# A change to a kernel

A Trainium2 kernel in raw Bass. Each change is traced through the code before it is run; then its result is given, and at the end why.

## The inputs

From the reference program:

~~~python
kernel_name = 'mk_flamingo_gated_d1_seqx_r4_4e4fe0'
~~~

The reference program's inputs, by name, type and shape:

~~~text
x: float32 [2, 1024, 256]
ctx_768: float32 [2, 64, 192]
g_xattn: float32 [1]
g_ffn: float32 [1]
L0_xattn_g_x: float32 [256]
L0_xattn_b_x: float32 [256]
L0_xattn_g_c: float32 [192]
L0_xattn_b_c: float32 [192]
L0_xattn_Wq: float32 [256, 1024]
L0_xattn_Wk: float32 [192, 1024]
L0_xattn_Wv: float32 [192, 1024]
L0_xattn_Wo: float32 [1024, 256]
L0_ffn_router_w: float32 [256, 8]
L0_ffn_router_b: float32 [8]
L0_ffn_w1: float32 [8, 256, 512]
L0_ffn_b1: float32 [8, 512]
L0_ffn_w2: float32 [8, 512, 256]
L0_ffn_b2: float32 [8, 256]
L0_ffn_sw1: float32 [2, 256, 512]
L0_ffn_sb1: float32 [2, 512]
L0_ffn_sw2: float32 [2, 512, 256]
L0_ffn_sb2: float32 [2, 256]
~~~

## The kernel

This version passes the check below. Parts that the changes do not touch are left out, as marked.

~~~python
import numpy as np
import concourse.bass as bass
from concourse import mybir
from contextlib import ExitStack
F32 = mybir.dt.float32
F32R = mybir.dt.float32r
I32 = mybir.dt.int32
U32 = mybir.dt.uint32
ALU = mybir.AluOpType
ACT = mybir.ActivationFunctionType
AX = mybir.AxisListType
P = 128
BATCH, SEQ, D = 2, 1024, 256
TOK = BATCH * SEQ
NT = TOK // P
TPB = SEQ // P
KD = D // P
# ... lines 18 to 21 left out
E, S, HID = 8, 2, 512
HC = HID // P
SHC = S * HC
TOPK = 2
SLOT_TILES = TOK * TOPK // P + E - 1
SLOTS = SLOT_TILES * P
SUB = 256
TPS = SUB // P
NSUB = TOK // SUB
EARLY = 6
PAIRS = SHC // 2
# ... lines 33 to 37 left out
GROUPS = ((0, 4), (4, 8), (8, NT))
RANK_TILES = NT // 2
RANKED = (slice(0, RANK_TILES), slice(RANK_TILES, NT))
LEAD = 4
# ... lines 42 to 47 left out
def build(nc, x, ctx, g_xattn, g_ffn, g_x, b_x, g_c, b_c, Wq, Wk, Wv, Wo,
          router_w, router_b, w1, b1, w2, b2, sw1, sb1, sw2, sb2, out):
    st = ExitStack()
    with st:
        def sb(name, shape, dt=F32):
            return st.enter_context(nc.sbuf_tensor(name, shape, dt))
        def sem(name):
            return st.enter_context(nc.semaphore(name))
        psum = st.enter_context(nc.psum_tensor("psum", [P, 8 * BANK], F32))
        bank = [psum[:, i * BANK:(i + 1) * BANK] for i in range(8)]
# ... lines 58 to 60 left out
        HT_WORDS, W_WORDS, SW_WORDS = SHC * SUB, E * HC * D, S * KD * HID
        AT_X = 0
        AT_COLS = AT_X + NT * D
        AT_Y = AT_COLS + 2 * KD * SUB
        AT_YT = AT_Y + 2 * KC * INNER
        AT_W = AT_YT + KD * TOK
        AT_SW = AT_W + 2 * W_WORDS
        AT_STEP = AT_SW + 4 * SW_WORDS
# ... lines 69 to 82 left out
        yT = at_words("yT", [P, NT, KD, P], AT_YT)
# ... lines 84 to 88 left out
        w2_raw = at_words("w2_raw", [P, E, HC, D], AT_W2)
        w2_s = split("w2", [P, E, HC, D], AT_W2_HI, AT_W2)
# ... lines 91 to 93 left out
        sw2_s = [v[:, SW_WORDS:].rearrange("p (m n) -> p m n", m=SHC) for v in sw_s]
# ... lines 95 to 98 left out
        def row_of(word, specs):
            got = []
            for name, shape, dt in specs:
                got.append(at_words(name, shape, word, dt))
                word += int(np.prod(shape[1:]))
                word = -(-word // 8) * 8
            return got, word
        (ctx_sb, cn, cnT, kbd, wqT), end = row_of(AT_W + 2 * A_WORDS, [
            ("ctx_sb", [P, CDIM], F32), ("cn", [P, CDIM], F32), ("cnT", [P, KC, P], F32),
            ("kbd", [P, NPAIR, BATCH, P], F32), ("wqT", [P, NPAIR, KD, P], F32)])
# ... lines 109 to 116 left out
        PADT, PADE = RANK_TILES // 2, E // 2
# ... lines 118 to 140 left out
        run_t, run_e = ((run_a0, run_a1), (run_b0, run_b1)), (run_e0, run_e1)
# ... lines 142 to 146 left out
        early = shared_buffers("early", AT_COLS, AT_STEP)
        SUB_WORDS = 2 * KD * SUB + 4 * SUB + 2 * HT_WORDS
        late = shared_buffers("late", AT_W + W_WORDS, AT_W + W_WORDS + 2 * KD * SUB)
        final = shared_buffers("final", AT_W + W_WORDS + SUB_WORDS, AT_W2)
# ... lines 151 to 160 stand in the diff
        sb1_col = vec_col[:, 0:SHC]
        gx_col, bx_col = (vec_col[:, SHC + i * KD:SHC + (i + 1) * KD] for i in range(2))
        gc_col, bc_col = (cvec_col[:, i * KC:(i + 1) * KC] for i in range(2))
        b1_col = vec_col[:, NVEC - E * HC:]
# ... lines 165 to 183 left out
        ld_ctx, ld_cvec, ld_k, ld_v, ld_o, ld_small, ld_gate, ld_b2 = (
            sem(n) for n in ("ld_ctx", "ld_cvec", "ld_k", "ld_v", "ld_o", "ld_small", "ld_gate", "ld_b2"))
        NX, NQ = 4, 2
        ld_q = [sem(f"ld_q{i}") for i in range(NQ)]
        ld_x = [sem(f"ld_x{i}") for i in range(NX)]
        ld_sw, ld_w1, ld_w2 = (sem(n) for n in ("ld_sw", "ld_w1", "ld_w2"))
        consts, consts_a, counters, zeros_ready, names_filled, rows_zeroed, b2_hi, b2_ready = (
            sem(n) for n in ("consts", "consts_a", "counters", "zeros_ready", "names_filled", "rows_zeroed", "b2_hi",
                             "b2_ready"))
        cst_ready, cmv_ready, cve_ready, crc_ready, cn_ready, cnt_psum, cnt_ready = (
            sem(n) for n in ("cst_ready", "cmv_ready", "cve_ready", "crc_ready", "cn_ready", "cnt_psum", "cnt_ready"))
        kv_zeroed, cvec_psum, cvec_ready, vec_psum, vec_ready, kv_psum, kv_ready, wqt_psum, wqt_ready = (
            sem(n) for n in ("kv_zeroed", "cvec_psum", "cvec_ready", "vec_psum", "vec_ready", "kv_psum", "kv_ready",
                             "wqt_psum", "wqt_ready"))
        wqt_act = sem("wqt_act")
        fold_psum, fold_hi, fold_lo, vw_psum, vw_hi, vw_lo = (
            sem(n) for n in ("fold_psum", "fold_hi", "fold_lo", "vw_psum", "vw_hi", "vw_lo"))
        st1_ready, mv1_ready, r1_step, r1_ready, tg_ready, htg_ready = (
            sem(n) for n in ("st1_ready", "mv1_ready", "r1_step", "r1_ready", "tg_ready", "htg_ready"))
        z_ready, zt_psum, xn_raw_ready, xn_hi_ready, xn_ready, s_psum, max_ready, sub_ready, exp_ready = (
            sem(n) for n in ("z_ready", "zt_psum", "xn_raw_ready", "xn_hi_ready", "xn_ready", "s_psum", "max_ready",
                             "sub_ready", "exp_ready"))
        half_ready, sum_ready, rcp_ready, p_ready, pt_psum, pt_hi_ready, pt_lo_ready, o_psum = (
            sem(n) for n in ("half_ready", "sum_ready", "rcp_ready", "p_ready", "pt_psum", "pt_hi_ready", "pt_lo_ready",
                             "o_psum"))
        x1_ready, st2_ready, mv2_ready, ve2_ready, r2_ready, y_ready = (
            sem(n) for n in ("x1_ready", "st2_ready", "mv2_ready", "ve2_ready", "r2_ready", "y_ready"))
# ... lines 211 to 221 stand in the diff
        names_ready, weights_kept, scattered = sem("names_ready"), sem("weights_kept"), sem("scattered")
        pair_summed, summed = sem("pair_summed"), sem("summed")
        table_loaded = [sem(f"table_loaded{i}") for i in range(IN_FLIGHT)]
        got = [sem(f"got{i}") for i in range(NT // GROUP_OUT)]
        xsl_loaded = [sem(f"xsl_loaded{i}") for i in range(2)]
        xt_psum, xt_hi, xt_lo, b1_ready, h_psum, h_ready, ht_psum, ht_raw, ht_hi, ht_lo, ye_psum, ye_ready = (
            sem(n) for n in ("xt_psum", "xt_hi", "xt_lo", "b1_ready", "h_psum", "h_ready", "ht_psum", "ht_raw", "ht_hi",
                             "ht_lo", "ye_psum", "ye_ready"))
        y_stored = [sem(f"y_stored{i}") for i in range(2)]
        bias_psum = sem("bias_psum")
        out_ready, out_stored = sem("out_ready"), sem("out_stored")
# ... lines 233 to 243 left out
        LOOP0, LOOP1 = LEAD, NT - LEAD
# ... lines 245 to 254 left out
        def attention(eng, step, before={}):
            for i in range(STEPS.start, LOOP0):
                if i in before:
                    before[i]()
                step(i, i % 2, lambda t: 0 <= t < NT, i)
            with eng.Fori(0, (LOOP1 - LOOP0) // TOGETHER) as j:
                for u in range(TOGETHER):
                    step(LOOP0 + u + j * TOGETHER, u % 2, lambda t: True, None)
            for i in range(LOOP1, STEPS.stop):
                if i in before:
                    before[i]()
                step(i, i % 2, lambda t: 0 <= t < NT, i)
        SW_PIECES = LOOP1 - LOOP0
        SW_PIECE = 2 * SW_WORDS // SW_PIECES
        SPLIT = 2
# ... lines 270 to 283 stand in the diff
        ROUTED1 = SLOT_TILES - 2
        UNROLL = 8
        assert (ROUTED1 - ROUTED0) % UNROLL == 0 and UNROLL % IN_FLIGHT == 0
# ... lines 287 to 291 left out
        def routed(eng, step, before={}):
# ... lines 293 to 311 left out
        def _(sp):
# ... lines 313 to 347 left out
            sp.wait_ge(pos_ready, TOPK * len(RANKED))
            sp.wait_ge(names_filled, 16)
            sp.dma_start(w2_raw[:, :, :, :], w2.rearrange("e (m p) n -> p e m n", p=P)).then_inc(ld_w2, 16)
# ... lines 351 to 378 left out
        def _(pool):
# ... lines 380 to 405 left out
            def twice_first(n_group):
                first, end = GROUPS[n_group]
                g, n = slice(first, end), n_group * 6
                pool.wait_ge(mv1_ready, end)
                nc.gpsimd.tensor_scalar(ve1[:, g], mv1[:, g, 1], EPS, None, ALU.add).then_inc(r1_step, 1)
# ... lines 411 to 414 left out
            def twice_last(n_group):
                first, end = GROUPS[n_group]
# ... lines 417 to 420 left out
                nc.gpsimd.tensor_scalar(rq[:, g], rq[:, g], EPS, None, ALU.add).then_inc(r1_step, 1)
# ... lines 422 to 425 left out
            def twice(n_group):
                twice_first(n_group)
                twice_last(n_group)
            def beside_last():
# ... lines 430 to 432 left out
            def step(i, par, has, fixed):
# ... lines 434 to 440 left out
                if has(i - 1):
                    pool.wait_ge(mv2_ready, i)
                    nc.gpsimd.tensor_tensor(ve2[:, q:q + 1], mv2[:, q, 1:2], eps_col[:, :], ALU.add).then_inc(ve2_ready, 1)
# ... lines 444 to 454 left out
                def split_columns():
                    if has(i + 3):
                        pool.wait_ge(xn_hi_ready, i + 4)
                        nc.gpsimd.tensor_tensor(xn_lo[:, q, :, :], xn_raw[:, q, :, :], xn_hi[:, q, :, :].bitcast(F32),
                                                ALU.subtract).then_inc(xn_ready, 1)
# ... lines 460 to 467 left out
                if fixed == -1:
                    twice_last(2)
                if fixed is None:
                    piece = bass.ds((i - LOOP0) * SW_PIECE, SW_PIECE)
# ... lines 472 to 478 stand in the diff
                                        cols_h[:, :, :, :].bitcast(F32), ALU.subtract).then_inc(cols_ready, 1)
            turns = [(n, k, t) for n in range(len(RANKED)) for k in range(TOPK) for t in range(NT)[RANKED[n]]]
            def name(first, end):
                for n, k, t in turns[first:end]:
                    pool.wait_ge(pos_ready, n * TOPK + k + 1)
                    if (n, k, t) == turns[0]:
                        pool.wait_ge(names_filled, 16)
                        pool.wait_ge(names_ready, 2 * TOPK)
# ... lines 487 to 506 stand in the diff
                    pool.wait_ge(xt_psum, s - 1)
                nc.gpsimd.indirect_dma_start(xsl[:, s % 2, :], None, y_rows,
                                             bass.IndirectOffsetOnAxis(ap=table[:, s, 0:1].bitcast(I32), axis=0)
                                             ).then_inc(xsl_loaded[s % 2], 16)
            def scatter(s):
                pool.wait_ge(ye_ready, s + 1)
                nc.gpsimd.indirect_dma_start(y_tok, bass.IndirectOffsetOnAxis(ap=table[:, s, 1:2].bitcast(I32), axis=0),
# ... lines 514 to 527 stand in the diff
                if s >= 3:
                    scatter(s - 3)
            for s in range(SLOT_TILES - 3, SLOT_TILES):
                scatter(s)
        @block.scalar
        def _(act):
# ... lines 534 to 589 left out
            def step(i, par, has, fixed):
# ... lines 591 to 633 left out
                if fixed is None:
                    act.wait_ge(ld_sw, 32)
                    piece = bass.ds((i - LOOP0) * SW_PIECE, SW_PIECE)
                    nc.scalar.activation(sw_s[0][:, piece], sw_raw[:, piece], ACT.Copy).then_inc(sw_hi_ready, 1)
            def columns(c, buffers):
                nc.scalar.activation(buffers[0][0][:, :, :, :], yT[:, bass.ds(c * TPS, TPS), :, :], ACT.Copy
                                     ).then_inc(cols_hi, 1)
            def w1_copy(e):
                if e == 0:
                    act.wait_ge(ld_w1, 16)
                nc.scalar.activation(w1_s[0][:, e, :, :], w1_raw[:, e, :, :], ACT.Copy).then_inc(w1_hi_ready, 1)
            W2_FREE = {1: 0, 2: 0, 3: 0, 4: 0, 5: 2, 6: 4, 7: 6, 0: 6}
            def w2_copy(e):
                if e == W2_SPLIT[0]:
                    act.wait_ge(ld_w2, 16)
# ... lines 649 to 658 stand in the diff
                        last = nc.scalar.activation(stage[:, j % 2, u, :], bank[2 + j][:, u * SUB:(u + 1) * SUB], ACT.Gelu,
                                                    bias=sb1_col[:, 2 * j + u:2 * j + u + 1])
# ... lines 661 to 668 stand in the diff
            def warm_gelu():
                nc.scalar.activation(warm[:, :], minus_half[:, 0:1], ACT.Gelu)
# ... lines 671 to 682 stand in the diff
            columns(1, early)
            exponent(1)
            warm_gelu()
            def copies(c):
                return ([lambda e=e: w1_copy(e) for e in W1_HI.get(c, ())]
# ... lines 688 to 696 stand in the diff
                nc.scalar.activation(xsT_hi[:, :, :], bank[par][:, 0:D].rearrange("p (k n) -> p k n", k=KD), ACT.Copy
                                     ).then_inc(xt_hi, 1)
            def output(s, par):
# ... lines 700 to 704 left out
            def step(s, par, u):
# ... lines 706 to 716 left out
                for m in range(HC):
                    last = nc.scalar.activation(hr[:, m, :], bank[4 + par][:, m * P:(m + 1) * P], ACT.Gelu,
                                                bias=b1_cur[:, par, m:m + 1])
# ... lines 720 to 726 stand in the diff
            columns(LAST, final)
            output(SLOT_TILES - 1, (SLOT_TILES - 1) % 2)
            shared(EARLY, late)
            shared(LAST, final)
        @block.tensor
        def _(pe):
# ... lines 733 to 768 left out
            def fold(half):
                for n in FOLD_HALVES[half]:
                    if n in WQ_DVE:
                        pe.wait_ge(wqt_ready, WQ_DVE.index(n) + 1)
                    if n in WQ_ACT:
                        pe.wait_ge(wqt_act, WQ_ACT.index(n) + 1)
# ... lines 775 to 807 left out
            def step(i, par, has, fixed):
# ... lines 809 to 892 left out
            def hidden(c, buffers, pairs=range(PAIRS)):
                (cols_h, cols_l), _, _ = buffers
                pe.wait_ge(cols_ready, c + 1)
                for j in pairs:
                    if not peeled(c) or c >= 1:
                        pe.wait_ge(sh_raw, (c - 1) * PAIRS + (j + 1))
                    for u in range(2):
                        s, hc = (2 * j + u) // HC, (2 * j + u) % HC
                        n = 0
                        for w_part, x_part in ((sw1_s[0], cols_h), (sw1_s[1], cols_h), (sw1_s[0], cols_l)):
                            for k in range(KD):
                                last = nc.tensor.matmul(bank[2 + j][:, u * SUB:(u + 1) * SUB],
                                                        w_part[:, s, k, hc * P:(hc + 1) * P], x_part[:, :, k, :],
                                                        start=(n == 0), stop=(n == 3 * KD - 1))
                                n += 1
                    last.then_inc(sh_psum, 1)
# ... lines 909 to 921 left out
            def project(c, buffers, with_bias=True, with_later=False, middle=None, acc=ACC, bias=None):
                _, _, (hT_h, hT_l) = buffers
                def products(j, h_part, w_parts, start=False, stop=False):
                    for t in range(TPS):
                        for m in (2 * j, 2 * j + 1):
                            for w_part in w_parts:
                                last = nc.tensor.matmul(bank[acc + t][:, 0:D], h_part[:, m, t * P:(t + 1) * P],
                                                        w_part[:, m, :],
                                                        start=start and m == 2 * j and w_part is w_parts[0],
# ... lines 931 to 944 stand in the diff
                            nc.tensor.matmul(bank[acc + t][:, 0:D], bias_w[:, slot, t * P:(t + 1) * P], bias_rows[:, :],
                                             start=False, stop=False)
                        if with_later:
                            later_biases(c)
# ... lines 949 to 954 stand in the diff
                fold(0)
                fold(1)
            COUNTS = RANK_TILES * E
            def count_choices(n, ahead, totals):
                pe.wait_ge(chosen_ready, n + 1)
                group = chosen[:, RANKED[n], :].rearrange("p t e -> p (t e)")
                nc.tensor.matmul(ahead, before[:, :], group, start=True, stop=True)
                nc.tensor.matmul(totals, ones[:, :], group, start=True, stop=True).then_inc(count_psum, 1)
# ... lines 963 to 974 stand in the diff
            project(1, early, with_bias=False)
            def shared_step(c, buffers, with_later=False, middle=None):
                hidden(c, buffers, HALVES[0])
                bias_columns(c, 2 if with_later else 1)
# ... lines 979 to 1003 left out
            def step(s, par, u):
# ... lines 1005 to 1015 left out
                if not peeled(s) or s + 1 < SLOT_TILES:
                    fetch(s + 1, u + 1)
# ... lines 1018 to 1025 stand in the diff
                if not peeled(s) or s >= 2:
                    pe.wait_ge(ht_raw, s - 1)
                for m in range(HC):
                    last = nc.tensor.transpose(bank[4 + par][:, m * P:(m + 1) * P], hs[:, m * P:(m + 1) * P], ident[:, :])
# ... lines 1030 to 1033 left out
            pe.wait_ge(w1_ready, E)
            pe.wait_ge(sh_raw, EARLY * PAIRS)
# ... lines 1036 to 1044 left out
            pe.wait_ge(sh_raw, LAST * PAIRS + TPS)
            project(LAST, final, acc=LAST_ACC, bias=(EARLY, 1))
        @block.vector
        def _(dve):
# ... lines 1049 to 1058 left out
            def rank_tables():
                for r in (*run_t[0], *run_t[1], *run_e):
                    nc.vector.memset(r[:, :, :] if len(r.shape) == 3 else r[:, :], 0.0).then_inc(tables_ready, 1)
                dve.wait_ge(counters, 4)
                nc.vector.tensor_copy(iota_e[:, :], iota_e_i[:, :]).then_inc(tables_ready, 1)
                nc.vector.tensor_copy(iota_tile[:, :], iota_tile_i[:, :]).then_inc(tables_ready, 1)
                nc.vector.tensor_copy(iota_slot[:, :], iota_slot_i[:, :]).then_inc(tables_ready, 1)
                dve.wait_ge(tables_ready, TABLES - 1)
                nc.vector.tensor_scalar(first_row[:, :], iota_e[:, :], float(TOK), None, ALU.mult).then_inc(tables_ready, 1)
# ... lines 1068 to 1083 left out
            def fold_rest(half):
                for n in FOLD_HALVES[half]:
# ... lines 1086 to 1089 left out
                    nc.vector.tensor_tensor(part[1], bank[FOLD_BANK + n % 4].rearrange("p (c b n) -> p c b n", c=2, b=BATCH),
                                            part[0].bitcast(F32), ALU.subtract).then_inc(fold_lo, 1)
# ... lines 1092 to 1095 left out
            def values_rest(pieces):
                for n in pieces:
# ... lines 1098 to 1100 left out
                    nc.vector.tensor_tensor(VW[1][:, b, c:c + 2, :], bank[VW_BANKS[n]].rearrange("p (c n) -> p c n", c=2),
                                            VW[0][:, b, c:c + 2, :].bitcast(F32), ALU.subtract).then_inc(vw_lo, 1)
            def small_things():
# ... lines 1104 to 1112 left out
            def step(i, par, has, fixed):
# ... lines 1114 to 1122 left out
                if has(i + 4):
# ... lines 1124 to 1130 left out
                    nc.vector.tensor_scalar(zbuf[:, par, :], xs_all[:, at(t), :].rearrange("p a d -> p (a d)"),
                                            mv1[:, at(t), 0:1].rearrange("p a d -> p (a d)"), r1[:, at(t)],
                                            ALU.subtract, ALU.mult).then_inc(z_ready, 1)
# ... lines 1134 to 1139 left out
                    nc.vector.bn_aggr(mv2[:, q, :], st2[:, q, :]).then_inc(mv2_ready, 1)
                if has(i):
                    dve.wait_ge(pt_psum, i * 2 + 2)
# ... lines 1143 to 1148 stand in the diff
                    alone()
                    dve.wait_ge(half_ready, i + 2)
                    nc.vector.tensor_reduce(sm[:, q, :], half_sum[:, :, :], AX.X, ALU.add).then_inc(sum_ready, 1)
# ... lines 1152 to 1169 left out
                if has(i - 2):
# ... lines 1171 to 1173 left out
                    nc.vector.tensor_tensor(lg[:, par, :], bank[0][:, 0:E], rb_bc[:, :], ALU.add).then_inc(l_ready, 1)
# ... lines 1175 to 1177 left out
                if has(i + 2):
# ... lines 1179 to 1181 left out
                    nc.vector.tensor_tensor(Eb[par][:, :, :], scores, mx[:, par, :].unsqueeze(2).broadcast_to([P, H, CTX]),
                                            ALU.subtract).then_inc(sub_ready, 1)
# ... lines 1184 to 1188 left out
            dve.wait_ge(r1_ready, 1)
            count = [0]
            def link(ins):
# ... lines 1192 to 1197 stand in the diff
                    dve.wait_ge(tables_ready, TABLES)
                dve.wait_ge(top_kept, 2 * (n + 1) * RANK_TILES)
                nc.vector.tensor_tensor(dif[:, g], val[:, g, 1], val[:, g, 0], ALU.subtract).then_inc(dif_ready, 1)
                for k in range(TOPK):
                    link(nc.vector.tensor_tensor(oh[:, k, g, :], iota_e[:, :].unsqueeze(1).broadcast_to([P, RANK_TILES, E]),
                                                 idx[:, g, k].unsqueeze(2).broadcast_to([P, RANK_TILES, E]), ALU.is_equal))
                nc.vector.tensor_tensor(chosen[:, g, :], oh[:, 0, g, :], oh[:, 1, g, :], ALU.add).then_inc(chosen_ready, 1)
            def weigh(n):
                g = RANKED[n]
                dve.wait_ge(ex_ready, n + 1)
                link(nc.vector.tensor_scalar(den[:, g], ex[:, g], 1.0, None, ALU.add))
                link(nc.vector.reciprocal(prob[:, 0, g], den[:, g]))
                link(nc.vector.tensor_tensor(prob[:, 1, g], ex[:, g], prob[:, 0, g], ALU.mult))
                if n == 0:
# ... lines 1212 to 1229 stand in the diff
                                                 runs[a][:, PADT - d:PADT + RANK_TILES - d, :], ALU.add))
                    a, d = 1 - a, 2 * d
                assert a == 1
                dve.wait_ge(rank_read, n + 1)
                link(nc.vector.tensor_tensor(place[:, g, :], place[:, g, :], runs[a][:, PADT:, :], ALU.add))
            def position(n, k):
                g = RANKED[n]
                link(nc.vector.tensor_tensor(picked[:, k, g, :], oh[:, k, g, :], place[:, g, :], ALU.mult))
# ... lines 1238 to 1262 stand in the diff
                        comb_cur[:, n, :, :].rearrange("p t (n e) -> p t n e", n=COPIES)[:, :, :, 0:BIAS_ROWS],
                        comb[:, bass.ds(b * TPS, TPS), :].unsqueeze(2).broadcast_to([P, TPS, COPIES, BIAS_ROWS]))
                last.then_inc(comb_ready, 1)
            def bias_split(c, steps=1):
# ... lines 1267 to 1271 left out
                nc.vector.tensor_tensor(part, src[GAP:2 * GAP], part.bitcast(F32), ALU.subtract).then_inc(cur_ready, 1)
            def add_shared(c, t, done):
                dve.wait_ge(acc_psum, c * TPS + (t + 1))
                row = xs_all[:, at(c * TPS + t), :].rearrange("p a d -> p (a d)")
                nc.vector.scalar_tensor_tensor(row, bank[6 + t][:, 0:D], half_tg[:, 0:1], row, ALU.mult, ALU.add
                                               ).then_inc(done, 1)
            def add_later(c):
                dve.wait_ge(bias_psum, c - DELAY + 1)
                for t in range(TPS):
# ... lines 1281 to 1294 stand in the diff
            link(nc.vector.tensor_reduce(tiles_e[:, :], full_tile[:, :, :], AX.X, ALU.add))
            link(nc.vector.tensor_copy(run_e[0][:, PADE:], tiles_e[:, :]))
            f, d = 0, 1
            while d < E:
                link(nc.vector.tensor_tensor(run_e[1 - f][:, PADE:], run_e[f][:, PADE:], run_e[f][:, PADE - d:PADE + E - d],
# ... lines 1300 to 1315 stand in the diff
            link(nc.vector.tensor_reduce(moved_f[:, :], moved[:, :, :], AX.X, ALU.add))
            link(nc.vector.tensor_tensor(moved_f[:, :], moved_f[:, :], iota_slot[:, :], ALU.add))
            nc.vector.tensor_copy(name_tile[:, :], moved_f[:, :]).then_inc(routed_all, 1)
            dve.wait_ge(routed_all, 1)
            for t in range(TPS):
                add_shared(1, t, acc_free)
# ... lines 1322 to 1337 stand in the diff
                    add_later(c)
            def rests(c):
                return ([lambda e=e: w1_rest(e) for e in W1_LO.get(c, ())]
                        + [lambda e=e: w2_rest(e) for e in W2_LO.get(c, ())])
            def add_step(c):
# ... lines 1343 to 1355 stand in the diff
            bias_weights(EARLY, LAST)
            def turned(s, par):
                dve.wait_ge(xt_hi, s + 1)
                nc.vector.tensor_tensor(xsT_lo[:, :, :], bank[par][:, 0:D].rearrange("p (k n) -> p k n", k=KD),
                                        xsT_hi[:, :, :].bitcast(F32), ALU.subtract).then_inc(xt_lo, 1)
# ... lines 1361 to 1364 left out
            def step(s, par, u):
                if not peeled(s) or s >= 2:
                    dve.wait_ge(ht_raw, s - 1)
                nc.vector.tensor_copy(b1_cur[:, par, :], b1_col[:, bass.ds(expert(u) * HC, HC)]).then_inc(b1_ready, 1)
                dve.wait_ge(h_psum, s + 1)
                nc.vector.tensor_copy(hs[:, :], bank[2 + par][:, :]).then_inc(h_ready, 1)
# ... lines 1371 to 1384 left out
            def add_got(n):
                g = GROUPS_OUT[n]
                dve.wait_ge(got[g], 16 * TOPK)
                nc.vector.tensor_tensor(y_got[0][:, group(g), :], y_got[0][:, group(g), :], y_got[1][:, group(g), :],
                                        ALU.add).then_inc(pair_summed, 1)
                dve.wait_ge(pair_summed, n + 1)
                nc.vector.tensor_tensor(xs_all[:, group(g), :], xs_all[:, group(g), :], y_got[0][:, group(g), :],
                                        ALU.add).then_inc(summed, 1)
            def add_last(c, acc):
                for t in range(TPS):
                    dve.wait_ge(acc_psum, c * TPS + (t + 1))
                    nc.vector.scalar_tensor_tensor(xs_all[:, c * TPS + t, :], bank[acc + t][:, 0:D], half_tg[:, 0:1],
                                                   xs_all[:, c * TPS + t, :], ALU.mult, ALU.add).then_inc(out_ready, 1)
# ... lines 1398 to 1424 left out
~~~

## The check

Each version is built for the chip and then run in the instruction-level simulator with its race detector on. The run must end, and the outputs must be finite and agree with the reference within bounds. A version can fail by a data race, a semaphore race, a deadlock, NaN or inf, wrong values, a read of memory that it has not written, or a refusal by the build. The simulator fills memory that was never written with NaN and refuses most reads of bytes that still belong to an earlier tile.

## Change 1, to the kernel above

~~~diff
--- before.py
+++ after.py
@@ -151,10 +151,12 @@
         y_got = [at_words(f"y_got{i}", [P, NT, D], AT_W + i * NT * D) for i in range(2)]
         assert 2 * NT * D <= W_WORDS and SUB_WORDS + 2 * KD * SUB <= W_WORDS
         assert 4 * SUB + 2 * HT_WORDS <= W_WORDS
-        (xsl, xsT_hi, xsT_lo, hs, hr, hr_hi, hr_lo, ysl), end = row_of(AT_STEP, [
-            ("xsl", [P, 2, D], F32), ("xsT_hi", [P, KD, P], F32R), ("xsT_lo", [P, KD, P], F32R),
-            ("hs", [P, HID], F32), ("hr", [P, HC, P], F32), ("hr_hi", [P, 2, HC, P], F32R),
-            ("hr_lo", [P, 2, HC, P], F32R), ("ysl", [P, 2, D], F32)])
+        (hs, hr, xsl, xsT_hi, xsT_lo, ysl, hr_hi, hr_lo), end = row_of(AT_STEP, [
+            ("hs", [P, HID], F32), ("hr", [P, HC, P], F32), ("xsl", [P, 2, D], F32),
+            ("xsT_hi", [P, KD, P], F32R), ("xsT_lo", [P, KD, P], F32R), ("ysl", [P, 2, D], F32),
+            ("hr_hi", [P, 2, HC, P], F32R), ("hr_lo", [P, 2, HC, P], F32R)])
+        PAIR_WORDS = 2 * SUB
+        assert 2 * D == PAIR_WORDS and 2 * KD * P == PAIR_WORDS and HID + HC * P == 4 * SUB
         assert end <= AT_W2
         ident = sb("ident", [P, P])
         vec_col, cvec_col = sb("vec_col", [P, NVEC]), sb("cvec_col", [CK, NCVEC])
@@ -211,11 +213,12 @@
         y_kept = [sem(f"y_kept{i}") for i in range(2)]
         yt_psum, yt_ready, l_psum, l_ready, val_ready, idx_ready, top_kept = (
             sem(n) for n in ("yt_psum", "yt_ready", "l_psum", "l_ready", "val_ready", "idx_ready", "top_kept"))
-        sw_hi_ready, sw_ready, w1_hi_ready, w1_ready, w2_hi_ready, w2_dve, w2_pool = (
-            sem(n) for n in ("sw_hi_ready", "sw_ready", "w1_hi_ready", "w1_ready", "w2_hi_ready", "w2_dve", "w2_pool"))
-        tables_ready, rank_read = sem("tables_ready"), sem("rank_read")
+        sw_hi_ready, sw_ready, w1_hi_ready, w1_ready, w2_hi_ready, w2_ready = (
+            sem(n) for n in ("sw_hi_ready", "sw_ready", "w1_hi_ready", "w1_ready", "w2_hi_ready", "w2_ready"))
+        tables_ready, rank_read, runs_ready = sem("tables_ready"), sem("rank_read"), sem("runs_ready")
         route, chosen_ready, count_psum, dif_ready, ex_ready, pos_ready, routed_all = (
             sem(n) for n in ("route", "chosen_ready", "count_psum", "dif_ready", "ex_ready", "pos_ready", "routed_all"))
+        first_pair_used = sem("first_pair_used")
         cols_hi, cols_ready, comb_ready, ct_psum, bias_hi, cur_ready, sh_psum, sh_raw, sh_hi, sh_lo, acc_psum, acc_free = (
             sem(n) for n in ("cols_hi", "cols_ready", "comb_ready", "ct_psum", "bias_hi", "cur_ready", "sh_psum", "sh_raw",
                              "sh_hi", "sh_lo", "acc_psum", "acc_free"))
@@ -270,14 +273,13 @@
         W1_HI = {1: (0, 1, 2), 2: (3, 4, 5), 3: (6, 7)}
         W2_HI = {3: (1,), 4: (2, 3, 4, 5), 5: (6, 7)}
         W1_LO = {2: (0, 1, 2), 3: (3, 4, 5), 4: (6, 7)}
-        W2_LO = {4: (1,), 5: (2, 3, 4)}
+        W2_LO = {4: (1, 2), 5: (3, 4, 5, 6)}
         W2_SPLIT = (1, 2, 3, 4, 5, 6, 7, 0)
-        W2_POOL, W2_DVE = (5, 6), (1, 2, 3, 4, 7, 0)
         LATER = (0, 1)
-        NAMED_FIRST = 3
-        NAMED_BESIDE = ((0, 1, 1, 1, 3), (1, 1, 1, 1, 0))
+        NAMED_FIRST, NAMED_PACE = 4, 2
         DELAY = 3
         HALVES = (range(0, PAIRS // 2), range(PAIRS // 2, PAIRS))
+        FIRST_PAIRS = (range(0, 1), range(1, 3), range(3, PAIRS))
         def turn_of(c):
             return c - len(LATER)
         ROUTED0 = 5
@@ -472,7 +474,7 @@
                     pool.wait_ge(sw_hi_ready, i - (LOOP0 - 1))
                     nc.gpsimd.tensor_tensor(sw_s[1][:, piece], sw_raw[:, piece], sw_s[0][:, piece].bitcast(F32),
                                             ALU.subtract).then_inc(sw_ready, 1)
-            (cols_h, cols_l), stage, (hT_h, hT_l) = early
+            cols_h, cols_l = early[0]
             def columns_rest(c):
                 pool.wait_ge(cols_hi, c + 1)
                 nc.gpsimd.tensor_tensor(cols_l[:, :, :, :], yT[:, c * TPS:(c + 1) * TPS, :, :],
@@ -487,20 +489,10 @@
                     pool.wait_ge(weights_kept, n + 1)
                     nc.gpsimd.indirect_dma_start(names, bass.IndirectOffsetOnAxis(ap=pos[:, k, t:t + 1], axis=0),
                                                  named[:, k, t, :], None).then_inc(scattered, 16)
-            attention(pool, step, {-2: lambda: twice(1), NT - 2: beside_last, NT: lambda: name(0, NAMED_FIRST)})
-            done = NAMED_FIRST
-            for c in LATER:
-                for j in range(PAIRS):
-                    pool.wait_ge(sh_hi, c * PAIRS + j + 1)
-                    pair = slice(2 * j, 2 * j + 2)
-                    nc.gpsimd.tensor_tensor(hT_l[:, pair, :], stage[:, j % 2, :, :], hT_h[:, pair, :].bitcast(F32),
-                                            ALU.subtract).then_inc(sh_lo, 1)
-                    name(done, done + NAMED_BESIDE[c][j])
-                    done += NAMED_BESIDE[c][j]
-                columns_rest(c + 1)
-                name(done, done + NAMED_BESIDE[c][PAIRS])
-                done += NAMED_BESIDE[c][PAIRS]
-            name(done, len(turns))
+            attention(pool, step, {-2: lambda: twice(1), NT - 3: beside_last, NT: lambda: name(0, NAMED_FIRST)})
+            for n in range(NAMED_FIRST, len(turns), NAMED_PACE):
+                pool.wait_ge(sh_hi, 2 + (n - NAMED_FIRST) // NAMED_PACE)
+                name(n, n + NAMED_PACE)
             def gather(s):
                 pool.wait_ge(table_loaded[s % IN_FLIGHT], 16 * (s // IN_FLIGHT + 1))
                 if s >= 2:
@@ -514,14 +506,10 @@
                                              ysl[:, s % 2, :], None).then_inc(y_stored[s % 2], 16)
             for kept in y_kept:
                 pool.wait_ge(kept, 16 * NT // 2)
-            pool.wait_ge(sh_lo, EARLY * PAIRS - 1)
+            pool.wait_ge(sh_lo, (EARLY - 1) * PAIRS + 1)
+            pool.wait_ge(first_pair_used, 1)
             gather(0)
-            pool.wait_ge(sh_lo, EARLY * PAIRS)
             gather(1)
-            for e in W2_POOL:
-                pool.wait_ge(w2_hi_ready, W2_SPLIT.index(e) + 1)
-                nc.gpsimd.tensor_tensor(w2_s[1][:, e, :, :], w2_raw[:, e, :, :], w2_s[0][:, e, :, :].bitcast(F32),
-                                        ALU.subtract).then_inc(w2_pool, 1)
             for s in range(SLOT_TILES):
                 if s + 2 < SLOT_TILES:
                     gather(s + 2)
@@ -649,10 +637,12 @@
                 if W2_FREE[e]:
                     act.wait_ge(cols_ready, W2_FREE[e])
                 nc.scalar.activation(w2_s[0][:, e, :, :], w2_raw[:, e, :, :], ACT.Copy).then_inc(w2_hi_ready, 1)
-            def shared(c, buffers, pairs=range(PAIRS), copies=()):
+            def shared(c, buffers, pairs=range(PAIRS), copies=(), ahead=None):
                 _, stage, (hT_h, _) = buffers
                 for j in pairs:
                     act.wait_ge(sh_psum, c * PAIRS + (j + 1))
+                    if j == PAIRS - 1 and ahead:
+                        ahead()
                     if not (peeled(c) and (c in (0, LAST) and j < 2)):
                         act.wait_ge(sh_lo, c * PAIRS + (j - 1))
                     for u in range(2):
@@ -661,8 +651,8 @@
                     last.then_inc(sh_raw, 1)
                     act.wait_ge(sh_raw, c * PAIRS + (j + 1))
                     nc.scalar.activation(hT_h[:, 2 * j:2 * j + 2, :], stage[:, j % 2, :, :], ACT.Copy).then_inc(sh_hi, 1)
-                    if j < len(copies):
-                        copies[j]()
+                    for copy in copies[2:] if j == PAIRS - 1 else copies[j:j + 1] if j < 2 else ():
+                        copy()
             def fold_all_out():
                 fold_out(0)
                 fold_out(1)
@@ -671,12 +661,15 @@
             def exponent(n):
                 act.wait_ge(dif_ready, n + 1)
                 nc.scalar.activation(ex[:, RANKED[n]], dif[:, RANKED[n]], ACT.Exp).then_inc(ex_ready, 1)
+            def exponent_and_columns():
+                exponent(0)
+                first_columns()
             def first_columns():
                 act.wait_ge(yt_ready, TPS)
                 act.wait_ge(names_filled, 16)
                 columns(0, early)
             attention(act, step, {-3: fold_all_out, -2: values_blocks,
-                                  LOOP1 + 1: lambda: exponent(0), NT - 2: first_columns, NT - 1: warm_gelu,
+                                  NT - 3: exponent_and_columns, NT - 1: warm_gelu,
                                   NT: lambda: shared(0, early, range(1, 2)),
                                   NT + 1: lambda: shared(0, early, range(2, PAIRS))})
             act.wait_ge(yt_ready, NT)
@@ -688,9 +681,7 @@
                         + [lambda e=e: w2_copy(e) for e in W2_HI.get(c, ())])
             act.wait_ge(o_psum, NT)
             for c in range(1, EARLY):
-                shared(c, early, copies=copies(c))
-                if c + 1 < EARLY:
-                    columns(c + 1, early)
+                shared(c, early, copies=copies(c), ahead=(lambda: columns(c + 1, early)) if c + 1 < EARLY else None)
             w2_copy(0)
             def turned(s, par):
                 act.wait_ge(xt_psum, s + 1)
@@ -720,7 +711,7 @@
                 last.then_inc(ht_raw, 1)
                 act.wait_ge(ht_raw, s + 1)
                 nc.scalar.activation(hr_hi[:, par, :, :], hr[:, :, :], ACT.Copy).then_inc(ht_hi, 1)
-            act.wait_ge(sh_lo, EARLY * PAIRS)
+            act.wait_ge(sh_lo, (EARLY - 1) * PAIRS + 2)
             turned(0, 0)
             routed(act, step)
             output(SLOT_TILES - 2, SLOT_TILES % 2)
@@ -931,14 +922,15 @@
                                                         stop=stop and m == 2 * j + 1)
                         if stop:
                             last.then_inc(acc_psum, 1)
+                    return last
                 turn, slot = bias or (c, 0)
                 if acc == ACC:
                     pe.wait_ge(acc_free, c * TPS + TPS)
                 for j in range(PAIRS):
-                    if j == PAIRS - 1 and middle:
-                        middle()
                     pe.wait_ge(sh_hi, c * PAIRS + (j + 1))
-                    products(j, hT_h, sw2_s, start=(j == 0))
+                    used = products(j, hT_h, sw2_s, start=(j == 0))
+                    if j == 0 and middle:
+                        used.then_inc(first_pair_used, 1)
                     if j == 1 and with_bias:
                         pe.wait_ge(cur_ready, turn_of(turn) + 1)
                         for t in range(TPS):
@@ -949,6 +941,8 @@
                     if j >= 1:
                         pe.wait_ge(sh_lo, c * PAIRS + j)
                         products(j - 1, hT_l, sw2_s[0:1])
+                if middle:
+                    middle()
                 pe.wait_ge(sh_lo, c * PAIRS + PAIRS)
                 products(PAIRS - 1, hT_l, sw2_s[0:1], stop=True)
             def fold_all():
@@ -963,12 +957,13 @@
             def first_counts():
                 pe.wait_ge(sub_ready, NT - 1)
                 count_choices(0, bank[2][:, 0:COUNTS], bank[2][:, COUNTS:2 * COUNTS])
-            def hidden_first(half):
+            def hidden_first(n):
                 pe.wait_ge(rank_read, 1)
                 pe.wait_ge(sw_ready, SW_PIECES)
-                hidden(0, early, HALVES[half])
+                hidden(0, early, FIRST_PAIRS[n])
             attention(pe, step, {-3: fold_all, -2: value_heads, -1: values,
-                                 LOOP1 + 2: first_counts, NT - 1: lambda: hidden_first(0), NT: lambda: hidden_first(1)})
+                                 LOOP1 + 2: first_counts,
+                                 **{NT - 1 + n: lambda n=n: hidden_first(n) for n in range(len(FIRST_PAIRS))}})
             project(0, early, with_bias=False)
             count_choices(1, bank[0][:, 0:COUNTS], bank[1][:, 0:COUNTS])
             hidden(1, early)
@@ -1018,8 +1013,7 @@
                     turn(s + 1, 1 - par)
                 if not peeled(s) or s >= 2:
                     if peeled(s) and s == 2:
-                        pe.wait_ge(w2_dve, len(W2_DVE))
-                        pe.wait_ge(w2_pool, len(W2_POOL))
+                        pe.wait_ge(w2_ready, E)
                         pe.wait_ge(acc_free, EARLY * TPS + 2)
                     give(s - 2, par, u - 2)
                 pe.wait_ge(h_ready, s + 1)
@@ -1143,6 +1137,8 @@
                     dve.wait_ge(pt_hi_ready, i + 1)
                     nc.vector.tensor_tensor(pt_lo[:, :, :], psum[:, 6 * BANK:8 * BANK].rearrange("p (c n) -> p c n", c=NPAIR),
                                             pt_hi[:, :, :].bitcast(F32), ALU.subtract).then_inc(pt_lo_ready, 1)
+                if fixed == NT - 2:
+                    read_counts(0, bank[2][:, 0:COUNTS], bank[2][:, COUNTS:2 * COUNTS])
                 if fixed == -1:
                     values_rest(range(0, VW_FIRST))
                 if has(i + 1):
@@ -1192,6 +1188,17 @@
                 count[0] += 1
                 ins.then_inc(route, 1)
                 dve.wait_ge(route, count[0])
+            def columns_rest(c, buffers):
+                cols_h, cols_l = buffers[0]
+                dve.wait_ge(cols_hi, c + 1)
+                nc.vector.tensor_tensor(cols_l[:, :, :, :], yT[:, bass.ds(c * TPS, TPS), :, :],
+                                        cols_h[:, :, :, :].bitcast(F32), ALU.subtract).then_inc(cols_ready, 1)
+            def hidden_rest(c, j, buffers):
+                _, stage, (hT_h, hT_l) = buffers
+                dve.wait_ge(sh_hi, c * PAIRS + (j + 1))
+                pair = slice(2 * j, 2 * j + 2)
+                nc.vector.tensor_tensor(hT_l[:, pair, :], stage[:, j % 2, :, :], hT_h[:, pair, :].bitcast(F32),
+                                        ALU.subtract).then_inc(sh_lo, 1)
             def choose(n):
                 g = RANKED[n]
                 if n == 0:
@@ -1212,18 +1219,21 @@
                     dve.wait_ge(names_ready, 2 * TOPK)
                 nc.vector.tensor_scalar(named[:, :, g, 2], prob[:, :, g], tg[:, 1:2], None, ALU.mult
                                         ).then_inc(weights_kept, 1)
-            def rank(n, ahead, totals):
+            def read_counts(n, ahead, totals):
                 g = RANKED[n]
-                runs = run_t[n]
                 ahead, totals = (v.rearrange("p (t e) -> p t e", t=RANK_TILES) for v in (ahead, totals))
                 dve.wait_ge(count_psum, n + 1)
                 link(nc.vector.tensor_tensor(tot[:, g, :], totals,
                                              first_row[:, :].unsqueeze(1).broadcast_to([P, RANK_TILES, E]), ALU.subtract))
-                link(nc.vector.tensor_copy(runs[0][:, PADT:, :], totals))
+                nc.vector.tensor_copy(run_t[n][0][:, PADT:, :], totals).then_inc(runs_ready, 1)
                 nc.vector.tensor_tensor(place[:, g, :], ahead, tot[:, g, :], ALU.subtract).then_inc(rank_read, 1)
+            def rank(n):
+                g = RANKED[n]
+                runs = run_t[n]
+                dve.wait_ge(runs_ready, n + 1)
                 if n:
-                    link(nc.vector.tensor_tensor(runs[0][:, PADT, :], runs[0][:, PADT, :], run_t[n - 1][1][:, PADT + RANK_TILES - 1, :],
-                                                 ALU.add))
+                    link(nc.vector.tensor_tensor(runs[0][:, PADT, :], runs[0][:, PADT, :],
+                                                 run_t[n - 1][1][:, PADT + RANK_TILES - 1, :], ALU.add))
                 a, d = 0, 1
                 while d < RANK_TILES:
                     link(nc.vector.tensor_tensor(runs[1 - a][:, PADT:, :], runs[a][:, PADT:, :],
@@ -1238,25 +1248,16 @@
                 link(nc.vector.tensor_reduce(pos_f[:, k, g], picked[:, k, g, :], AX.X, ALU.add))
                 nc.vector.tensor_copy(pos[:, k, g], pos_f[:, k, g]).then_inc(pos_ready, 1)
             COUNTS = RANK_TILES * E
-            def first_ranks():
-                rank(0, bank[2][:, 0:COUNTS], bank[2][:, COUNTS:2 * COUNTS])
-            def first_weights():
+            def first_places():
+                rank(0)
                 position(0, 0)
                 weigh(0)
+            def last_places():
+                position(0, 1)
+                hidden_rest(0, 0, early)
             attention(dve, step, {-2: fold_and_statistics,
-                                  LOOP1: lambda: choose(0), LOOP1 + 1: small_things, LOOP1 + 2: first_ranks,
-                                  LOOP1 + 3: first_weights, LOOP1 + 4: lambda: position(0, 1)})
-            def columns_rest(c, buffers):
-                cols_h, cols_l = buffers[0]
-                dve.wait_ge(cols_hi, c + 1)
-                nc.vector.tensor_tensor(cols_l[:, :, :, :], yT[:, bass.ds(c * TPS, TPS), :, :],
-                                        cols_h[:, :, :, :].bitcast(F32), ALU.subtract).then_inc(cols_ready, 1)
-            def hidden_rest(c, j, buffers):
-                _, stage, (hT_h, hT_l) = buffers
-                dve.wait_ge(sh_hi, c * PAIRS + (j + 1))
-                pair = slice(2 * j, 2 * j + 2)
-                nc.vector.tensor_tensor(hT_l[:, pair, :], stage[:, j % 2, :, :], hT_h[:, pair, :].bitcast(F32),
-                                        ALU.subtract).then_inc(sh_lo, 1)
+                                  LOOP0 - 2: small_things, LOOP1: lambda: choose(0),
+                                  NT - 1: first_places, NT: last_places, NT + 1: lambda: hidden_rest(0, 1, early)})
             def bias_weights(*subs):
                 for n, b in enumerate(subs):
                     last = nc.vector.tensor_copy(
@@ -1281,14 +1282,19 @@
                     row = xs_all[:, at((c - DELAY) * TPS + t), :].rearrange("p a d -> p (a d)")
                     nc.vector.scalar_tensor_tensor(row, bank[1][:, t * D:(t + 1) * D], half_tg[:, 0:1], row, ALU.mult,
                                                    ALU.add)
+            hidden_rest(0, 2, early)
+            hidden_rest(0, 3, early)
+            columns_rest(1, early)
             choose(1)
             weigh(1)
             dve.wait_ge(htg_ready, 1)
             for t in range(TPS):
                 add_shared(0, t, acc_free)
-            rank(1, bank[0][:, 0:COUNTS], bank[1][:, 0:COUNTS])
-            for k in range(TOPK):
-                position(1, k)
+            read_counts(1, bank[0][:, 0:COUNTS], bank[1][:, 0:COUNTS])
+            rank(1)
+            position(1, 0)
+            hidden_rest(1, 0, early)
+            position(1, 1)
             upto = run_t[1][1][:, PADT:, :]
             link(nc.vector.tensor_tensor(full_tile[:, :, :], upto[:, RANK_TILES - 1, :].unsqueeze(2).broadcast_to([P, E, NT]),
                                          iota_tile[:, :].unsqueeze(1).broadcast_to([P, E, NT]), ALU.is_gt))
@@ -1300,16 +1306,20 @@
                                              ALU.add))
                 f, d = 1 - f, 2 * d
             ends = run_e[f][:, PADE:]
+            hidden_rest(1, 1, early)
             for k in range(TOPK):
                 link(nc.vector.tensor_tensor(ohp[:, k, :, :], oh[:, k, :, :],
                                              prob[:, k, :].unsqueeze(2).broadcast_to([P, NT, E]), ALU.mult))
             link(nc.vector.tensor_tensor(place[:, :, :], ohp[:, 0, :, :], ohp[:, 1, :, :], ALU.add))
             link(nc.vector.memset(comb[:, :, :], 1.0))
             link(nc.vector.tensor_scalar(comb[:, :, 0:E], place[:, :, :], float(S), None, ALU.mult))
+            hidden_rest(1, 2, early)
+            columns_rest(2, early)
             link(nc.vector.tensor_tensor(passed[:, :, :], iota_slot[:, :].unsqueeze(2).broadcast_to([P, SLOT_TILES, E - 1]),
                                          ends[:, 0:E - 1].unsqueeze(1).broadcast_to([P, SLOT_TILES, E - 1]), ALU.is_ge))
             link(nc.vector.tensor_reduce(emap_f[:, :], passed[:, :, :], AX.X, ALU.add))
             link(nc.vector.tensor_copy(emap[:, :], emap_f[:, :]))
+            hidden_rest(1, 3, early)
             link(nc.vector.tensor_scalar(unused[:, :], tiles_e[:, :], -1.0, float(NT), ALU.mult, ALU.add))
             link(nc.vector.tensor_tensor(moved[:, :, :], passed[:, :, :],
                                          unused[:, 0:E - 1].unsqueeze(1).broadcast_to([P, SLOT_TILES, E - 1]), ALU.mult))
@@ -1322,16 +1332,18 @@
             def w2_rest(e):
                 dve.wait_ge(w2_hi_ready, W2_SPLIT.index(e) + 1)
                 nc.vector.tensor_tensor(w2_s[1][:, e, :, :], w2_raw[:, e, :, :], w2_s[0][:, e, :, :].bitcast(F32),
-                                        ALU.subtract).then_inc(w2_dve, 1)
+                                        ALU.subtract).then_inc(w2_ready, 1)
             def w1_rest(e):
                 dve.wait_ge(w1_hi_ready, e + 1)
                 nc.vector.tensor_tensor(w1_s[1][:, e, :, :], w1_raw[:, e, :, :], w1_s[0][:, e, :, :].bitcast(F32),
                                         ALU.subtract).then_inc(w1_ready, 1)
-            def hidden_rests(c, buffers, with_later=False, rests=()):
+            def hidden_rests(c, buffers, with_later=False, rests=(), ahead=None):
                 for j in range(PAIRS):
                     hidden_rest(c, j, buffers)
                     if j == 1 and not (peeled(c) and c == LAST):
                         bias_split(c, 2 if with_later or (peeled(c) and c == EARLY) else 1)
+                    if j == PAIRS - 2 and ahead:
+                        columns_rest(ahead, buffers)
                     if j < len(rests):
                         rests[j]()
                 if with_later:
@@ -1343,13 +1355,11 @@
                 for t in range(TPS):
                     add_shared(c, t, acc_free)
             bias_weights(SPLIT)
-            hidden_rests(SPLIT, early, rests=rests(SPLIT))
-            columns_rest(SPLIT + 1, early)
+            hidden_rests(SPLIT, early, rests=rests(SPLIT), ahead=SPLIT + 1)
             for c in range(DELAY, DELAY + len(LATER)):
                 bias_weights(c, c - DELAY)
                 add_step(c - 1)
-                hidden_rests(c, early, with_later=True, rests=rests(c))
-                columns_rest(c + 1, early)
+                hidden_rests(c, early, with_later=True, rests=rests(c), ahead=c + 1)
             bias_weights(EARLY - 1)
             add_step(EARLY - 2)
             hidden_rests(EARLY - 1, early, rests=rests(EARLY - 1))
~~~

### Trace

1. The diff in order.
- The `row_of(AT_STEP, ...)` list is reordered: hs, hr, xsl, xsT_hi, xsT_lo, ysl, hr_hi, hr_lo.
- Semaphores: `w2_dve` and `w2_pool` merge into `w2_ready`; `runs_ready` and `first_pair_used` are new.
- Constants: `W2_LO`, `NAMED_PACE`, `FIRST_PAIRS`.
- Pool: loses the sub 0 and 1 hidden rests, `columns_rest(1)`, `columns_rest(2)` and two w2 splits; names are paced by `sh_hi`; `gather(0)` waits `sh_lo` 21 and `first_pair_used`; `beside_last` moves to step 13.
- Scalar: `ahead` columns, a new copy schedule, `first_columns` at step 13, `turned(0)` after `sh_lo` 22.
- Tensor: `middle` runs after the loop; hidden pairs of sub 0 spread over steps 15, 16, 17; one wait on `w2_ready`.
- Vector: `read_counts` split from `rank`, `small_things` at step 2, hidden rests interleaved with routing.

2. Layout. The early buffer at AT_STEP is stage 4*256 = 1024 words, then hT_h 8*256 = 2048 ([1024,3072)), then hT_l ([3072,5120)), by the terms of `SUB_WORDS`. The new row is hs [0,512), hr [512,1024), xsl [1024,1536), xsT_hi/lo [1536,2048), ysl [2048,2560), hr_hi [2560,3584), hr_lo [3584,4608). The new asserts give 512 = 512, 512 = 512, 1024 = 1024. Total and end do not change.

3. Does `gather(0)` or `gather(1)` overwrite live data? xsl is exactly hT_h pair 0 of sub 5. Its readers are Vector's `hidden_rest(5,0)`, which gives `sh_lo` 21, and `products(0, hT_h, sw2_s)` on Tensor. Pool waits `(EARLY - 1) * PAIRS + 1` = 21 and `first_pair_used`, incremented by the last matmul of that products call, after both t and both weight parts. The Trainium skill's TensorE page says matmuls complete in program order, so the last one covers the rest. Scalar's write precedes `sh_hi` 21. Ordered, given that `middle` is passed only for sub 5; the call is in left-out lines.

4. `turned(0,0)` writes xsT_hi over pair 1. Vector's read is covered by `sh_lo` 22. Tensor's read is covered by `xt_psum` 1, since `middle` now stands after all four hT_h products.

5. hr lies on stage[:,1], which Vector still reads in `hidden_rest(5,3)`, and Scalar now waits only 22 of 24. Can Gelu of slot 0 write hr early? It needs Tensor's slot 0 transposes, which need `h_ready` 1; Vector's `hs` copy comes after `hidden_rest(5,3)`. Tensor has also passed `sh_lo` 24 at the end of the project. The chain closes it. hs itself is written by Vector after it waited `sh_hi` 24, behind Scalar's stage reads. ysl, hr_hi and hr_lo are written behind slot products, so behind all hT reads.

6. Can `middle` deadlock? `middle` needs `gather(0)`; that needs pair 0 products and `hidden_rest(5,0)`, both earlier. It also needs the tables, so all 32 names. The loop runs n = 4, 6, ..., 30; waits `sh_hi` 2 up to 2+13 = 15, which is sub 3 pair 2. Scalar reaches 15 without the names. No cycle in printed lines.

7. Column reuse. At pair 3, Scalar waits `sh_psum` c*4+4 and then runs `ahead()`, overwriting cols_h: Tensor has read every pair of sub c. cols_l follows through `cols_hi`. Vector waits `cols_hi` c+2 after `hidden_rest(c,2)`; Scalar runs `ahead()` before its own `sh_lo` wait c*4+2, which Vector has already met. The lambda's `c` is used inside its own iteration. `cols_ready` gets 1 from Pool, then Vector's from 2 on; Vector's second follows `cols_hi` 2, which follows `sh_psum` 4, which follows the wait on 1. That leaves no semaphore race.

8. Copies. j=0 takes copies[0], j=1 copies[1], j=3 copies[2:]; four copies at c=4 all run, in the old order. Rests: c=4 is w1 6, 7 and w2 1, 2; c=5 is w2 3, 4, 5, 6, four entries for four pairs. `w2_rest(2)` at c=4 j=3 needs `w2_hi_ready` 2, given at c=4 j=0. `w2_rest(6)` at c=5 j=3 needs 6, given at c=5 j=0. Experts 7 and 0 were Vector's already, in left-out lines; 6 + 2 = 8 = E.

9. Sub 0 in the attention tail. Tensor gives pair 0 at step 15, pairs 1, 2 at 16, pair 3 at 17. Scalar takes pair 1 at 16, pairs 2, 3 at 17; pair 2 needs `sh_lo` 1 from Vector at 16, pair 3 needs 2 from Vector at 17. Vector's two need `sh_hi` 1 and 2; pair 1's copy is before Scalar's step 16, and pair 0's is earlier in left-out lines. Each wait points backwards. Then `hidden_rest(0,2)` and `(0,3)` follow before `columns_rest(1)`, while Scalar issues `columns(1)` right after attention.

10. `read_counts(0)` runs in Vector's step 14; Tensor's `first_counts` is before its step 14 and gives `count_psum` 1. Tensor's step 15 waits `rank_read` 1 before bank 2 is written. The `totals` copy is no longer waited on, but the later subtract on the same engine carries `rank_read`; the PSUM page calls VectorE's queue strict FIFO, and the copy has its own `runs_ready`, waited in `rank` before runs are read. `tot` is linked. `run_t` is padded ahead of the `tables_ready` wait in `choose(0)`, step 12.

11. Sub 1 interleave. `hidden_rest(1,0)` waits `sh_hi` 5; Scalar needs `exponent(1)`, fed by `choose(1)`, already issued. Its pair 2 needs `sh_lo` 5, given there. `read_counts(1)` needs Tensor past `project(0)`, which needs `sh_lo` 4, given before. `project(1)` needs `acc_free` 4 from `add_shared(0)`, also earlier.

12. Two places rest on left-out lines. Vector now writes hT_l pairs 0 and 1, words [3072,4096) of AT_STEP, at steps 16 and 17; does an attention buffer still live there? Vector's own last has(i) work is step 15; the layout is not printed. `small_things` at step 2 may wait on something late; its body is not printed. Neither shows a fault in printed lines.

13. `exponent(0)` stays at 13 = LOOP1+1; `first_columns` keeps its `yt_ready` and `names_filled` waits, and Pool's `beside_last` moves with it.

14. Weighing: every printed chain closes. The riskiest new access is `gather(0)` into hT_h pair 0, closed by `pool.wait_ge(first_pair_used, 1)` with `sh_lo` 21. What remains is aliasing of hT_l in the attention tail. The forecast is that the version passes.

Verdict before the run: it passes the check (chance of passing: 73 in 100).

### Result

The version passed the check. It also gave the right result on a Trainium2 chip.

## Why change 1 passed

A near version deadlocked:

~~~text
DeadlockException: Deadlock detected!
simulate(): machine quiescent with 45 timeline(s) still parked — deadlock:
  core 0 I-1861: parked on SemWait { wait: SyncWait { sync_type: semaphore, id: 179, ant_name: Some("yt_psum"), wait_mode: sem_ge_imm, wait_value: Some(15), wait_reg: None }, receive_overhead_ns: 4 }
  core 0 I-220: parked on SemWait { wait: SyncWait { sync_type: semaphore, id: 176, ant_name: Some("y_ready"), wait_mode: sem_ge_imm, wait_value: Some(15), wait_reg: None }, receive_overhead_ns: 0 }
[cut]
~~~

From that version to this one:

~~~diff
--- before.py
+++ after.py
@@ -662,4 +662,7 @@
                 act.wait_ge(dif_ready, n + 1)
                 nc.scalar.activation(ex[:, RANKED[n]], dif[:, RANKED[n]], ACT.Exp).then_inc(ex_ready, 1)
+            def exponent_and_columns():
+                exponent(0)
+                first_columns()
             def first_columns():
                 act.wait_ge(yt_ready, TPS)
@@ -667,5 +670,5 @@
                 columns(0, early)
             attention(act, step, {-3: fold_all_out, -2: values_blocks,
-                                  LOOP1 + 1: lambda: exponent(0), NT - 3: first_columns, NT - 1: warm_gelu,
+                                  NT - 3: exponent_and_columns, NT - 1: warm_gelu,
                                   NT: lambda: shared(0, early, range(1, 2)),
                                   NT + 1: lambda: shared(0, early, range(2, PAIRS))})
~~~

The place that could most easily have broken is Scalar's `before` table. `NT` is 2048/128 = 16, so `NT - 3` is 13, and `LOOP1 + 1` is 12 + 1 = 13 as well.

The near version wrote both `LOOP1 + 1: lambda: exponent(0)` and `NT - 3: first_columns` in one Python dict literal. The later equal key wins, so `exponent(0)` was never emitted. The kernel before the change used `NT - 2` = 14 for `first_columns`, so its two keys stayed apart.

Vector's `first_places` before step 15 calls `weigh(0)`, which waits `ex_ready` 1. Without `exponent(0)` the first increment would come from `exponent(1)`. That needs `dif_ready` 2 from `choose(1)`, which Vector issues only after attention. Vector therefore parks before its step 15. The printed waits, `yt_psum` at 15 and `y_ready` at 15, fit a pipeline starved from that step on. The park on `ex_ready` is not in the lines shown, so it is likely rather than read.

This version keeps one key, `NT - 3: exponent_and_columns`, whose body calls `exponent(0)` and then `first_columns()`. The deciding rule comes from the code and Python's dict semantics; no skill page is involved.

The trace in hindsight. Step 13 touched the decisive place: "`exponent(0)` stays at 13 = LOOP1+1". It did not follow that to `weigh(0)`'s wait on `ex_ready` 1, and no step traced that wait, so the largest risk was closed only in passing. Step 2's stage and hT offsets were inferred from `SUB_WORDS`. Steps 3 and 4 relied on left-out calls that pass `middle`, and step 8 on left-out splits of experts 7 and 0. Step 12's doubts, hT_l aliasing in the attention tail and `small_things` at step 2, met no fault in the simulator run; the chip run gave the right result.

To carry over. When callbacks are moved between steps in a dict keyed by expressions such as `LOOP1 + 1` and `NT - 3`, evaluate every key and look for equal ones, then follow each callback's increment to the engine that waits on it.
